# Graph attention layer with ELU, residual addition and layer normalization

A Trainium2 kernel in raw Bass, and a series of changes to it. Each change is traced through the code, then its result is given.

The kernel first projects `x` into `vals`, derives the per-node factors `gamma` and `beta` from the attention vectors, and keeps the column mean of the projection for rows without neighbours. It then runs 16 groups of 512 rows, each over 16 chunks of four 128-node tiles: the sync engine loads adjacency into `adj_ring`, the scalar engine turns it into `edge_ring`, the vector engine forms `wgt_ring`, and the tensor engine accumulates numerator and denominator in four PSUM banks. All three rings have four slots, and the semaphores `s_adj`, `s_edge`, `s_wgt` and `s_used` pass each slot on and hand it back. Two halves of PSUM alternate between groups, so the vector and scalar engines finish one group (division, ELU, residual, normalization) between the weight sweeps of the next. `x_t` is staged in the memory of `wgt_ring` before the first weights overwrite it.

## The reference

~~~python
import numpy as np
import jax
import jax.numpy as jnp
def _softmax(x, axis=-1):
    return jax.nn.softmax(x, axis=axis)
def _gelu(x):
    return jax.nn.gelu(x, approximate=True)
def _silu(x):
    return jax.nn.silu(x)
def _sigmoid(x):
    return jax.nn.sigmoid(x)
def _layernorm(x, axis=-1, eps=1e-05):
    m = jnp.mean(x, axis=axis, keepdims=True)
    v = jnp.var(x, axis=axis, keepdims=True)
    return (x - m) / jnp.sqrt(v + eps)
def _scatter_add(tgt, idx, src, axis=0):
    return tgt.at[idx].add(src)
def _segment_sum(src, seg, n):
    return jax.ops.segment_sum(src, seg, n)
kernel_name = 'mk_adj_resnorm_d1_adj_r2_75c012'
def setup_inputs(seed: int=0):
    np.random.seed(seed)
    _w = jnp.asarray
    def _rec_inputs():
        import jax
        import jax.numpy as jnp
        _gk = jax.random.key(seed)
        x = 0.0002279 + 0.9999 * jax.random.normal(jax.random.fold_in(_gk, 1), (8192, 128), jnp.float32)
        _a = jax.random.bernoulli(jax.random.fold_in(_gk, 2), 0.000488281, (8192, 8192))
        adj = _a.astype(jnp.int32)
        return (x, adj)
    x, adj = _rec_inputs()
    def _L0_gnn_setup():
        import jax, jax.numpy as jnp
        import numpy as np
        N = 4096
        IN_F = 128
        OUT_F = 128
        ALPHA = 0.2
        NEG_FILL = -9000000000000000.0
        key = jax.random.key(seed)
        k_adj, k_h, k_w, k_a = jax.random.split(key, 4)
        adj = jax.random.randint(k_adj, (N, N), 0, 2, dtype=jnp.int32)
        h = jax.random.normal(k_h, (N, IN_F), dtype=jnp.float32)
        W = jax.random.normal(k_w, (IN_F, OUT_F), dtype=jnp.float32) * (2.0 / (IN_F + OUT_F)) ** 0.5
        a = jax.random.normal(k_a, (2 * OUT_F, 1), dtype=jnp.float32) * (2.0 / (2 * OUT_F + 1)) ** 0.5
        return {'adj': adj, 'h': h, 'W': W, 'a': a}
    _L0_gnn_all = _L0_gnn_setup()
    _L0_gnn_in = {k: v for k, v in _L0_gnn_all.items() if k in ('W', 'a')}
    del _L0_gnn_all
    return {'x': x, 'adj': adj, 'L0_gnn_W': _L0_gnn_in['W'], 'L0_gnn_a': _L0_gnn_in['a']}
def reference(x, adj, L0_gnn_W, L0_gnn_a):
    import jax
    import jax.numpy as jnp
    def _L0_gnn_ref(adj, h, W, a):
        import jax, jax.numpy as jnp
        import numpy as np
        N = 4096
        IN_F = 128
        OUT_F = 128
        ALPHA = 0.2
        NEG_FILL = -9000000000000000.0
        Wh = h @ W
        Wh1 = Wh @ a[:OUT_F, :]
        Wh2 = Wh @ a[OUT_F:, :]
        e = jax.nn.leaky_relu(Wh1 + Wh2.T, ALPHA)
        attention = jnp.where(adj > 0, e, jnp.float32(NEG_FILL))
        attention = jax.nn.softmax(attention, axis=1)
        h_prime = attention @ Wh
        return jax.nn.elu(h_prime)
    x = _layernorm(x + _L0_gnn_ref(adj, x, L0_gnn_W, L0_gnn_a), axis=-1)
    return x
_drawn_inputs = setup_inputs
def setup_inputs(seed=0):
    import zlib
    import numpy as np
    out = dict(_drawn_inputs(seed))
    spreads = {}
    factors = {}
    for name, (base, spread) in spreads.items():
        noise = np.random.default_rng([zlib.crc32(name.encode()), seed]).standard_normal(out[name].shape)
        drawn = base * np.exp(spread * noise) if base else spread * noise
        out[name] = jnp.asarray(drawn.astype(out[name].dtype))
    for name, factor in factors.items():
        out[name] = (out[name] * factor).astype(out[name].dtype)
    return out
~~~

## The kernel

This version passes the check below.

~~~python
from contextlib import ExitStack
import concourse.bass as bass
from concourse import mybir
ALU = mybir.AluOpType
ACT = mybir.ActivationFunctionType
AX = mybir.AxisListType
F32 = mybir.dt.float32
BF16 = mybir.dt.bfloat16
I32 = mybir.dt.int32
RMAX = bass.bass_isa.ReduceOp.max
P = 128
ALPHA = 0.2
EPS = 1e-05
def gat_norm(nc, adj_t, x_t, x, w, w_t, a_t, out):
    N, F = x.shape
    JT = N // P
    IT = 4
    GW = IT * P
    G = N // GW
    CJ = adj_t.shape[2] // GW
    C = JT // CJ
    R = 4
    SW = C // R
    FV = F + 1
    FX = F + 2
    XD = 8
    XA = 2
    FOLDS = [512, 256, 128]
    WH_BANKS = [0, 2, 5]
    BANK = 512
    HALF = 2
    with ExitStack() as ctx:
        def sb(name, shape, dt=F32):
            return ctx.enter_context(nc.sbuf_tensor(name, shape, dt))
        def sem(name):
            return ctx.enter_context(nc.semaphore(name))
        adj_ring = sb("adj_ring", [P, R, CJ, GW], I32)
        edge_ring = sb("edge_ring", [P, R, CJ, GW], BF16)
        wgt_ring = sb("wgt_ring", [P, R, CJ, GW])
        gamma = sb("gamma", [P, 2, GW])
        gamma_rows = sb("gamma_rows", [JT, P])
        vals = sb("vals", [P, JT, FX])
        beta = sb("beta", [P, JT])
        clip = sb("clip", [P, JT])
        w_ext = sb("w_ext", [P, FX])
        w_tr = sb("w_tr", [P, F])
        a_sb = sb("a_sb", [P, 2])
        wa1 = sb("wa1", [P, P])
        ident = sb("ident", [P, P])
        ones = sb("ones", [1, P])
        tmax_p = sb("tmax_p", [P, 1])
        tmax_1 = sb("tmax_1", [1, 1])
        tmax = sb("tmax", [P, 3])
        eps_sb = sb("eps_sb", [P, 1])
        xfold = sb("xfold", [P, XA + N // XD])
        xsum = sb("xsum", [P, 1])
        xmean = sb("xmean", [P, P])
        wh_mean = sb("wh_mean", [P, 1, F])
        x_in = sb("x_in", [P, IT, F])
        lone = sb("lone", [P, IT, 1])
        den = sb("den", [P, IT, 1])
        rden = sb("rden", [P, IT, 1])
        agg = sb("agg", [P, IT, F])
        unif = sb("unif", [P, IT, F])
        neg = sb("neg", [P, IT, F])
        expd = sb("expd", [P, IT, F])
        res = sb("res", [P, IT, F])
        stats = sb("stats", [P, IT, 6])
        mdif = sb("mdif", [P, IT, 1])
        msum = sb("msum", [P, IT, 1])
        vsum = sb("vsum", [P, IT, 1])
        mean = sb("mean", [P, IT, 1])
        sdev = sb("sdev", [P, IT, 1])
        rstd = sb("rstd", [P, IT, 1])
        y_out = sb("y_out", [P, IT, F])
        psum = ctx.enter_context(nc.psum_tensor("psum", [P, 8, BANK], F32))
        gamma_dram = nc.dram_tensor("gamma_dram", [JT, P], F32, kind="Internal").ap()
        gamma_groups = gamma_dram.rearrange("(g t) p -> g (t p)", t=IT)
        xt_flat = wgt_ring[:, :, :, :].rearrange("p r q i -> p (r q i)")
        XC = N // XD
        SLOT = CJ * GW
        s_small = sem("s_small")
        s_xt = [sem(f"s_xt{r}") for r in range(XD)]
        s_adj = [sem(f"s_adj{r}") for r in range(R)]
        s_const = sem("s_const")
        s_id0 = sem("s_id0")
        s_ident = sem("s_ident")
        s_wa = sem("s_wa")
        s_wasb = sem("s_wasb")
        s_wh = sem("s_wh")
        s_wh_dve = sem("s_wh_dve")
        s_wh_act = sem("s_wh_act")
        s_s0 = sem("s_s0")
        s_clip = sem("s_clip")
        s_clip_t = sem("s_clip_t")
        s_gamma0 = sem("s_gamma0")
        s_gamma_row = sem("s_gamma_row")
        s_gamma_st = sem("s_gamma_st")
        s_gamma = sem("s_gamma")
        s_tp = sem("s_tp")
        s_tpt = sem("s_tpt")
        s_t1 = sem("s_t1")
        s_tb = sem("s_tb")
        s_tmax = sem("s_tmax")
        s_beta = sem("s_beta")
        s_vals = sem("s_vals")
        s_xs = sem("s_xs")
        s_xs_act = sem("s_xs_act")
        s_xsum = sem("s_xsum")
        s_mean = sem("s_mean")
        s_edge = sem("s_edge")
        s_wgt = sem("s_wgt")
        s_used = sem("s_used")
        s_bank = [sem(f"s_bank{p}") for p in range(2)]
        s_epi = sem("s_epi")
        s_neg_h = sem("s_neg_h")
        s_exp = sem("s_exp")
        s_var = sem("s_var")
        s_sd = sem("s_sd")
        s_rstd = sem("s_rstd")
        s_xin = sem("s_xin")
        s_xused = sem("s_xused")
        s_y = sem("s_y")
        s_out = sem("s_out")
        s_last = [sem(f"s_last{k}") for k in range(2)]
        s_half = sem("s_half")
        s_yfree = sem("s_yfree")
        x_rows = x.rearrange("(g t p) f -> g p t f", t=IT, p=P)
        out_rows = out.rearrange("(g t p) f -> g p t f", t=IT, p=P)
        def wh_banks(b):
            first = WH_BANKS[b % len(WH_BANKS)]
            return psum[:, first:first + 2, 0:HALF * FX]
        block = ctx.enter_context(nc.Block())
        @block.sync
        def _(sp):
            sp.dma_start(w_tr[:, :], w_t).then_inc(s_small, 16)
            sp.dma_start(a_sb[:, :], a_t).then_inc(s_small, 16)
            sp.dma_start(w_ext[:, 0:F], w).then_inc(s_small, 16)
            for r in range(XD):
                sp.dma_start(xt_flat[:, r * XC:(r + 1) * XC], x_t[:, r * XC:(r + 1) * XC]).then_inc(s_xt[r], 16)
            for r in range(R):
                sp.dma_start(adj_ring[:, r].rearrange("p q i -> p (q i)"), adj_t[r]).then_inc(s_adj[r], 16)
            with sp.Fori(1, G * SW) as k:
                for r in range(R):
                    sp.wait_ge(s_edge, k * R + (r + 1 - R))
                    sp.dma_start(adj_ring[:, r].rearrange("p q i -> p (q i)"),
                                 adj_t[bass.ds(k * R + r, 1)].rearrange("o p n -> (o p) n")).then_inc(s_adj[r], 16)
        @block.gpsimd
        def _(pool):
            nc.gpsimd.memset(ident[:, :], 0.0).then_inc(s_id0, 1)
            pool.wait_ge(s_id0, 1)
            nc.gpsimd.affine_select(out=ident[:, :], in_=ident[:, :], compare_op=ALU.not_equal, fill=1.0, base=0,
                                    pattern=[[-1, P]], channel_multiplier=1).then_inc(s_ident, 1)
            pool.sem_inc(s_yfree, 1)
            fold = xfold[:, XA:XA + XC]
            pool.wait_ge(s_xt[XA], 16)
            pool.wait_ge(s_xt[XA + 1], 16)
            nc.gpsimd.tensor_tensor(fold, xt_flat[:, XA * XC:(XA + 1) * XC], xt_flat[:, (XA + 1) * XC:(XA + 2) * XC],
                                    ALU.add).then_inc(s_xs, 1)
            for k in range(XA + 2, XD):
                pool.wait_ge(s_xt[k], 16)
                pool.wait_ge(s_xs, k - XA - 1)
                nc.gpsimd.tensor_tensor(fold, fold, xt_flat[:, k * XC:(k + 1) * XC], ALU.add).then_inc(s_xs, 1)
            for k, half in enumerate(FOLDS):
                pool.wait_ge(s_xs, XD - XA - 1 + k)
                nc.gpsimd.tensor_tensor(fold[:, 0:half], fold[:, 0:half], fold[:, half:2 * half],
                                        ALU.add).then_inc(s_xs, 1)
            pool.dma_start(x_in[:, :, :], x_rows[0]).then_inc(s_xin, 16)
            pool.wait_ge(s_gamma_row, 1)
            pool.dma_start(gamma_dram, gamma_rows[:, :]).then_inc(s_gamma_st, 16)
            pool.wait_ge(s_gamma_st, 16)
            pool.dma_start(gamma[:, 1, :], gamma_groups[1].partition_broadcast(P)).then_inc(s_gamma, 16)
            def load_x(g):
                pool.wait_ge(s_xused, g)
                rows = x_rows[g] if isinstance(g, int) else x_rows[bass.ds(g, 1)].rearrange("o p t f -> (o p) t f")
                pool.dma_start(x_in[:, :, :], rows).then_inc(s_xin, 16)
            def stored(g):
                pool.wait_ge(s_out, g * 16 + 16)
                pool.sem_inc(s_yfree, 1)
            with pool.Fori(0, G // 2 - 1) as m:
                for par in range(2):
                    load_x(m * 2 + (par + 1))
                    pool.dma_start(gamma[:, par, :], gamma_groups[bass.ds(m * 2 + (par + 2), 1)].rearrange(
                        "o n -> (o n)").partition_broadcast(P)).then_inc(s_gamma, 16)
                    stored(m * 2 + par)
            load_x(G - 1)
            stored(G - 2)
        @block.scalar
        def _(act):
            def edges(c, r, first=False):
                act.wait_ge(s_adj[r], c * 16 + 16)
                if not first:
                    act.wait_ge(s_wgt, c * R + (r + 1 - R))
                nc.scalar.activation(edge_ring[:, r].rearrange("p q i -> p (q i)"),
                                     adj_ring[:, r].rearrange("p q i -> p (q i)"), ACT.Relu).then_inc(s_edge, 1)
            for b in range(1, JT // 4, 2):
                act.wait_ge(s_wh, b + 1)
                nc.scalar.copy(vals[:, 4 * b:4 * b + 4, :].rearrange("p (k h) f -> p k (h f)", h=HALF),
                               wh_banks(b)).then_inc(s_wh_act, 1)
                if b // 2 < XA:
                    act.wait_ge(s_xt[b // 2], 16)
                    nc.scalar.activation(edge_ring[:, R - 1 - b // 2].rearrange("p q i -> p (q i)")[:, 0:XC],
                                         xt_flat[:, b // 2 * XC:(b // 2 + 1) * XC], ACT.Copy,
                                         accum_out=xfold[:, b // 2:b // 2 + 1]).then_inc(s_xs_act, 1)
            edges(0, 0, True)
            act.wait_ge(s_tmax, 3)
            nc.scalar.activation(beta[:, :], vals[:, :, F], ACT.Exp, bias=tmax[:, 1:2],
                                 scale=1 - ALPHA).then_inc(s_beta, 1)
            act.wait_ge(s_beta, 1)
            nc.scalar.activation(vals[:, :, F], vals[:, :, F], ACT.Exp, bias=tmax[:, 2:3],
                                 scale=ALPHA).then_inc(s_beta, 1)
            act.wait_ge(s_clip, 1)
            nc.scalar.activation(gamma[:, 0, :], gamma[:, 0, :], ACT.Exp, scale=-(1 - ALPHA)).then_inc(s_gamma0, 1)
            act.wait_ge(s_clip_t, 1)
            nc.scalar.activation(gamma_rows[:, :], psum[0:JT, 6, 0:P], ACT.Exp,
                                 scale=-(1 - ALPHA)).then_inc(s_gamma_row, 1)
            act.wait_ge(s_xs_act, XA)
            for r in range(1, R):
                edges(0, r, True)
            with act.Fori(1, SW) as k:
                for r in range(R):
                    edges(k, r)
            def exp_h(n, ts=slice(0, IT)):
                act.wait_ge(s_neg_h, n + 1)
                nc.scalar.activation(expd[:, ts, :], neg[:, ts, :], ACT.Exp).then_inc(s_exp, 1)
            def sqrt_var(n, ts=slice(0, IT)):
                act.wait_ge(s_var, n + 1)
                nc.scalar.activation(sdev[:, ts, :], vsum[:, ts, :], ACT.Sqrt, bias=eps_sb[:, :],
                                     scale=1.0 / F).then_inc(s_sd, 1)
            with act.Fori(0, G - 1) as g:
                for sweep in range(SW):
                    for r in range(R):
                        edges((g + 1) * SW + sweep, r)
                    if sweep == 0:
                        exp_h(g)
                    if sweep == 1:
                        sqrt_var(g)
                act.wait_ge(s_y, g + 1)
                act.dma_start(out_rows[bass.ds(g, 1)].rearrange("o p t f -> (o p) t f"), y_out[:, :, :]
                              ).then_inc(s_out, 16)
            halves = [slice(0, IT // 2), slice(IT // 2, IT)]
            for k, ts in enumerate(halves):
                exp_h(G - 1 + k, ts)
            for k, ts in enumerate(halves):
                sqrt_var(G - 1 + k, ts)
            for k, ts in enumerate(halves):
                act.wait_ge(s_y, G + k)
                act.dma_start(out_rows[G - 1][:, ts, :], y_out[:, ts, :]).then_inc(s_last[k], 16)
            act.wait_ge(s_out, 16 * (G - 1))
            act.wait_ge(s_last[0], 16)
            act.wait_ge(s_last[1], 16)
        @block.vector
        def _(dve):
            nc.vector.memset(eps_sb[:, :], EPS).then_inc(s_const, 1)
            nc.vector.memset(ones[:, :], 1.0).then_inc(s_const, 1)
            dve.wait_ge(s_wa, 1)
            nc.vector.tensor_copy(w_ext[:, F:F + 1], psum[:, 4, 1:2]).then_inc(s_wasb, 1)
            nc.vector.tensor_copy(w_ext[:, F + 1:FX], psum[:, 4, 0:1]).then_inc(s_wasb, 1)
            nc.vector.tensor_copy(wa1[:, :], psum[:, 4, 0:1].to_broadcast([P, P])).then_inc(s_wasb, 1)
            for b in range(0, JT // 4, 2):
                dve.wait_ge(s_wh, b + 1)
                nc.vector.tensor_copy(vals[:, 4 * b:4 * b + 4, :].rearrange("p (k h) f -> p k (h f)", h=HALF),
                                      wh_banks(b)).then_inc(s_wh_dve, 1)
            dve.wait_ge(s_wh_dve, JT // 8)
            dve.wait_ge(s_wh_act, JT // 8)
            nc.vector.tensor_reduce(tmax_p[:, :], vals[:, :, F], AX.X, ALU.max).then_inc(s_tp, 1)
            dve.wait_ge(s_tpt, 1)
            nc.vector.tensor_reduce(tmax_1[:, :], psum[0:1, 6, 0:P], AX.X, ALU.max).then_inc(s_t1, 1)
            dve.wait_ge(s_tb, 1)
            nc.vector.tensor_scalar(tmax[:, 1:2], psum[:, 4, 0:1], -(1 - ALPHA), None, ALU.mult).then_inc(s_tmax, 1)
            nc.vector.tensor_scalar(tmax[:, 2:3], psum[:, 4, 0:1], -ALPHA, None, ALU.mult).then_inc(s_tmax, 1)
            nc.vector.tensor_copy(tmax[:, 0:1], psum[:, 4, 0:1]).then_inc(s_tmax, 1)
            dve.wait_ge(s_tmax, 3)
            dve.wait_ge(s_s0, 1)
            nc.vector.tensor_scalar(gamma[:, 0, :], psum[:, 7, :], tmax[:, 0:1], 0.0,
                                    ALU.add, ALU.max).then_inc(s_clip, 1)
            nc.vector.tensor_scalar(clip[:, :], vals[:, :, F + 1], tmax[:, 0:1], 0.0,
                                    ALU.add, ALU.max).then_inc(s_clip, 1)
            dve.wait_ge(s_xs_act, XA)
            dve.wait_ge(s_xs, XD - XA - 1 + len(FOLDS))
            nc.vector.tensor_reduce(xsum[:, :], xfold[:, 0:XA + FOLDS[-1]], AX.X, ALU.add).then_inc(s_xsum, 1)
            dve.wait_ge(s_xsum, 1)
            nc.vector.tensor_scalar(xmean[:, :], xsum[:, 0:1].to_broadcast([P, P]), 1.0 / N, None,
                                    ALU.mult).then_inc(s_xsum, 1)
            dve.wait_ge(s_beta, 2)
            def weights(g, par, sweep):
                for r in range(R):
                    c = g * C + sweep * R + r
                    if isinstance(g, int) and g == 0:
                        jts = slice((sweep * R + r) * CJ, (sweep * R + r + 1) * CJ)
                        nc.vector.tensor_tensor(vals[:, jts, 0:F], vals[:, jts, 0:F],
                                                vals[:, jts, F:F + 1].to_broadcast([P, CJ, F]),
                                                ALU.mult).then_inc(s_vals, 1)
                        dve.wait_ge(s_gamma0, 1)
                    dve.wait_ge(s_edge, c + 1)
                    dve.wait_ge(s_used, c + 1)
                    for q in range(CJ):
                        jt = (sweep * R + r) * CJ + q
                        op = nc.vector.scalar_tensor_tensor(
                            out=wgt_ring[:, r, q, :], in0=gamma[:, par, :], scalar=beta[:, jt:jt + 1], in1=edge_ring[:, r, q, :],
                            op0=ALU.max, op1=ALU.min)
                    op.then_inc(s_wgt, 1)
            HEAD_STEPS, BODY_STEPS = 6, 7
            STEPS = HEAD_STEPS + BODY_STEPS
            def attended(n, e0, bank_free, par, ts=slice(0, IT)):
                b0, k = 4 * par, ts.stop - ts.start
                num = psum[:, b0 + ts.start:b0 + ts.stop, 0:F]
                dps = psum[:, b0 + ts.start:b0 + ts.stop, F:FV]
                nc.vector.tensor_scalar(lone[:, ts, :], dps, 0.0, None, ALU.is_equal).then_inc(s_epi, 1)
                dve.wait_ge(s_epi, e0 + 1)
                nc.vector.tensor_tensor(den[:, ts, :], dps, lone[:, ts, :], ALU.add).then_inc(s_epi, 1)
                nc.vector.tensor_tensor(unif[:, ts, :], wh_mean[:, :, :].to_broadcast([P, k, F]),
                                        lone[:, ts, :].to_broadcast([P, k, F]), ALU.mult).then_inc(s_epi, 1)
                dve.wait_ge(s_epi, e0 + 3)
                nc.vector.reciprocal(rden[:, ts, :], den[:, ts, :]).then_inc(s_epi, 1)
                dve.wait_ge(s_epi, e0 + 4)
                nc.vector.tensor_tensor(agg[:, ts, :], num, rden[:, ts, :].to_broadcast([P, k, F]),
                                        ALU.mult).then_inc(s_bank[par], 1)
                dve.wait_ge(s_bank[par], bank_free)
                nc.vector.tensor_tensor(agg[:, ts, :], agg[:, ts, :], unif[:, ts, :], ALU.add).then_inc(s_epi, 1)
                dve.wait_ge(s_epi, e0 + 5)
                nc.vector.tensor_scalar(neg[:, ts, :], agg[:, ts, :], 0.0, None, ALU.min).then_inc(s_neg_h, 1)
                nc.vector.tensor_scalar(agg[:, ts, :], agg[:, ts, :], 0.0, -1.0, ALU.max, ALU.add).then_inc(s_epi, 1)
                dve.wait_ge(s_epi, e0 + 6)
                nc.vector.tensor_tensor(agg[:, ts, :], agg[:, ts, :], x_in[:, ts, :], ALU.add).then_inc(s_xused, 1)
            def residual(n, e0, ts=slice(0, IT)):
                dve.wait_ge(s_xused, n + 1)
                dve.wait_ge(s_exp, n + 1)
                nc.vector.tensor_tensor(res[:, ts, :], agg[:, ts, :], expd[:, ts, :], ALU.add).then_inc(s_epi, 1)
                dve.wait_ge(s_epi, e0 + 1)
                for t in range(ts.start, ts.stop):
                    op = nc.vector.bn_stats(stats[:, t, :], res[:, t, :])
                op.then_inc(s_epi, 1)
                dve.wait_ge(s_epi, e0 + 2)
                nc.vector.tensor_tensor(mdif[:, ts, :], stats[:, ts, 1:2], stats[:, ts, 4:5],
                                        ALU.subtract).then_inc(s_epi, 1)
                nc.vector.tensor_tensor(msum[:, ts, :], stats[:, ts, 1:2], stats[:, ts, 4:5],
                                        ALU.add).then_inc(s_epi, 1)
                nc.vector.tensor_tensor(vsum[:, ts, :], stats[:, ts, 2:3], stats[:, ts, 5:6],
                                        ALU.add).then_inc(s_epi, 1)
                dve.wait_ge(s_epi, e0 + 5)
                nc.vector.scalar_tensor_tensor(out=mdif[:, ts, :], in0=mdif[:, ts, :], scalar=F / 4,
                                               in1=mdif[:, ts, :], op0=ALU.mult, op1=ALU.mult).then_inc(s_epi, 1)
                nc.vector.tensor_scalar(mean[:, ts, :], msum[:, ts, :], 0.5, None, ALU.mult).then_inc(s_epi, 1)
                dve.wait_ge(s_epi, e0 + 7)
                nc.vector.tensor_tensor(vsum[:, ts, :], vsum[:, ts, :], mdif[:, ts, :], ALU.add).then_inc(s_var, 1)
            def normed(n, ts=slice(0, IT)):
                dve.wait_ge(s_sd, n + 1)
                nc.vector.reciprocal(rstd[:, ts, :], sdev[:, ts, :]).then_inc(s_rstd, 1)
                dve.wait_ge(s_rstd, n + 1)
                for t in range(ts.start, ts.stop):
                    op = nc.vector.tensor_scalar(y_out[:, t, :], res[:, t, :], mean[:, t, 0:1], rstd[:, t, 0:1],
                                                 ALU.subtract, ALU.mult)
                op.then_inc(s_y, 1)
            def group(g, before, half, par):
                dve.wait_ge(s_gamma, g * 16)
                weights(g, par, 0)
                dve.wait_ge(s_used, g * C + R)
                dve.wait_ge(s_xin, g * 16)
                attended(before, before * STEPS, half + 2, 1 - par)
                weights(g, par, 1)
                residual(before, before * STEPS + HEAD_STEPS)
                weights(g, par, 2)
                dve.wait_ge(s_yfree, g)
                normed(before)
                weights(g, par, 3)
            weights(0, 0, 0)
            dve.wait_ge(s_mean, 1)
            nc.vector.tensor_copy(wh_mean[:, 0, :], psum[:, 4, 0:F]).then_inc(s_bank[1], 1)
            for sweep in range(1, SW):
                weights(0, 0, sweep)
            with dve.Fori(0, G // 2 - 1) as m:
                group(m * 2 + 1, m * 2, m, 1)
                group(m * 2 + 2, m * 2 + 1, m, 0)
            group(G - 1, G - 2, G // 2 - 1, 1)
            halves = [slice(0, IT // 2), slice(IT // 2, IT)]
            e0 = (G - 1) * STEPS
            dve.wait_ge(s_xin, G * 16)
            dve.wait_ge(s_half, G)
            for k, ts in enumerate(halves):
                if k:
                    dve.wait_ge(s_used, G * C + R)
                attended(G - 1 + k, e0 + k * HEAD_STEPS, G // 2 + 1 + k, 1, ts)
            for k, ts in enumerate(halves):
                residual(G - 1 + k, e0 + 2 * HEAD_STEPS + k * BODY_STEPS, ts)
            dve.wait_ge(s_yfree, G)
            for k, ts in enumerate(halves):
                normed(G - 1 + k, ts)
        @block.tensor
        def _(pe):
            pe.wait_ge(s_small, 48)
            nc.tensor.matmul(psum[:, 4, 0:2], w_tr[:, :], a_sb[:, :], start=True, stop=True).then_inc(s_wa, 1)
            pe.wait_ge(s_wasb, 3)
            for b in range(JT // 4):
                if b % 2 == 0:
                    pe.wait_ge(s_xt[b // 2], 16)
                if b >= len(WH_BANKS):
                    last = b - len(WH_BANKS)
                    pe.wait_ge([s_wh_dve, s_wh_act][last % 2], last // 2 + 1)
                for q in range(4):
                    jt = 4 * b + q
                    op = nc.tensor.matmul(wh_banks(b)[:, q // HALF, (q % HALF) * FX:(q % HALF + 1) * FX],
                                          xt_flat[:, jt * P:(jt + 1) * P], w_ext[:, :], start=True, stop=True)
                op.then_inc(s_wh, 1)
            nc.tensor.matmul(psum[:, 7, :], wa1[:, :], xt_flat[:, 0:GW], start=True, stop=True).then_inc(s_s0, 1)
            pe.wait_ge(s_ident, 1)
            pe.wait_ge(s_tp, 1)
            nc.tensor.transpose(psum[0:1, 6, 0:P], tmax_p[:, :], ident[:, :]).then_inc(s_tpt, 1)
            pe.wait_ge(s_const, 2)
            pe.wait_ge(s_t1, 1)
            nc.tensor.matmul(psum[:, 4, 0:1], ones[:, :], tmax_1[:, :], start=True, stop=True).then_inc(s_tb, 1)
            pe.sem_inc(s_bank[0], 1)
            pe.wait_ge(s_clip, 2)
            nc.tensor.transpose(psum[0:JT, 6, 0:P], clip[:, :], ident[:, :]).then_inc(s_clip_t, 1)
            pe.wait_ge(s_xsum, 2)
            nc.tensor.matmul(psum[:, 4, 0:F], xmean[:, :], w_ext[:, 0:F], start=True, stop=True).then_inc(s_mean, 1)
            pe.sem_inc(s_used, R)
            def product(par, r, q, t, jt):
                return nc.tensor.matmul(psum[:, 4 * par + t, 0:FV], wgt_ring[:, r, q, t * P:(t + 1) * P],
                                        vals[:, jt, 0:FV], start=(jt == 0), stop=(jt == JT - 1))
            def products(g, par):
                for n in range(C - 1):
                    pe.wait_ge(s_wgt, g * C + (n + 1))
                    for q in range(CJ):
                        for t in range(IT):
                            op = product(par, n % R, q, t, n * CJ + q)
                    op.then_inc(s_used, 1)
                pe.wait_ge(s_wgt, g * C + C)
                for t in range(IT):
                    for q in range(CJ):
                        op = product(par, (C - 1) % R, q, t, (C - 1) * CJ + q)
                    if t == IT // 2 - 1:
                        op.then_inc(s_half, 1)
                op.then_inc(s_used, 1)
            with pe.Fori(0, G // 2) as m:
                for par in range(2):
                    pe.wait_ge(s_bank[par], m + 1)
                    products(m * 2 + par, par)
def kernel(x, adj, L0_gnn_W, L0_gnn_a):
    import numpy as np
    import concourse.bacc as bacc
    from concourse.bass_utils import run_bass_kernel_spmd
    x = np.ascontiguousarray(x)
    adj = np.asarray(adj)
    w = np.ascontiguousarray(L0_gnn_W)
    n = x.shape[0]
    rows, tiles = 512, 4
    adj_t = adj.reshape(n // rows, rows, n // (tiles * 128), tiles, 128).transpose(0, 2, 4, 3, 1)
    arrays = {
        "adj_t": np.ascontiguousarray(adj_t).reshape(-1, 128, tiles * rows),
        "x_t": np.ascontiguousarray(x.T),
        "x": x,
        "w": w,
        "w_t": np.ascontiguousarray(w.T),
        "a_t": np.ascontiguousarray(np.asarray(L0_gnn_a).reshape(2, -1).T),
    }
    nc = bacc.Bacc("TRN2", target_bir_lowering=False, num_devices=1)
    args = [nc.dram_tensor(k, v.shape, mybir.dt.from_np(v.dtype), kind="ExternalInput").ap()
            for k, v in arrays.items()]
    out = nc.dram_tensor("out", x.shape, F32, kind="ExternalOutput").ap()
    gat_norm(nc, *args, out)
    r = run_bass_kernel_spmd(nc, [arrays], core_ids=[0])
    return r.results[0]["out"]
~~~

## The check

Each version is built for the chip and then run in the instruction-level simulator with its race detector on. The run must end, and the outputs must be finite and agree with the reference within bounds. A version can fail by a data race (a PSUM bank conflict among them), a semaphore race, a deadlock, NaN or inf, wrong values, a read of memory that it has not written, or a refusal by the build. The simulator fills memory that was never written with NaN and refuses most reads of bytes that still belong to an earlier tile.

## Change 1, to the kernel above

~~~diff
--- before.py
+++ after.py
@@ -419,7 +419,7 @@
                 return nc.tensor.matmul(psum[:, 4 * par + t, 0:FV], wgt_ring[:, r, q, t * P:(t + 1) * P],
                                         vals[:, jt, 0:FV], start=(jt == 0), stop=(jt == JT - 1))
             def products(g, par):
-                for n in range(C - 1):
+                for n in range(C - 2):
                     pe.wait_ge(s_wgt, g * C + (n + 1))
                     for q in range(CJ):
                         for t in range(IT):
@@ -427,11 +427,12 @@
                     op.then_inc(s_used, 1)
                 pe.wait_ge(s_wgt, g * C + C)
                 for t in range(IT):
-                    for q in range(CJ):
-                        op = product(par, (C - 1) % R, q, t, (C - 1) * CJ + q)
+                    for n in range(C - 2, C):
+                        for q in range(CJ):
+                            op = product(par, n % R, q, t, n * CJ + q)
                     if t == IT // 2 - 1:
                         op.then_inc(s_half, 1)
-                op.then_inc(s_used, 1)
+                op.then_inc(s_used, 2)
             with pe.Fori(0, G // 2) as m:
                 for par in range(2):
                     pe.wait_ge(s_bank[par], m + 1)
~~~

The change moves chunk `C - 2` of each group into the closing tile-by-tile loop of `products`, which now ends with one `s_used` increment of 2. Two things are to be checked: whether `weights` can produce chunk `C - 1` before `s_used` counts chunk `C - 2`, and whether every `s_used` and `s_half` wait is still met only after the reads it stands for.

`pe.sem_inc(s_used, R)` grants four credits, so `dve.wait_ge(s_used, c + 1)` admits chunk `c` once `c - 3` chunks are counted. Inside a group, chunks 14 and 15 need 11 and 12. The shortened loop counts 14, chunks 0 to 13, before the tensor engine reaches `pe.wait_ge(s_wgt, g * C + C)`. Both remaining chunks can be produced, and that wait is met.

The Trainium skill's PSUM page has matmuls complete in program order. The increment of 2 sits on the last matmul, behind every read of chunks 14 and 15, and the group total stays 14 + 2 = 16. The next group's chunks 0 and 1 reuse the slots of chunks 12 and 13, counted in the loop. Its chunks 2 and 3 need 15 and 16 counts, so they wait for the increment of 2, as does `dve.wait_ge(s_used, g * C + R)`.

`s_half` fires after `t = 1` has taken `jt` up to 63, so two banks are finished while only the banks of `t` 2 and 3 are still written. Each bank receives `jt` 0 to 63 once, with `start` at 0.

Verdict: it passes the check.

Result: the version passed the check.

## Change 2, on top of change 1

~~~diff
--- before.py
+++ after.py
@@ -214,7 +214,6 @@
             act.wait_ge(s_clip_t, 1)
             nc.scalar.activation(gamma_rows[:, :], psum[0:JT, 6, 0:P], ACT.Exp,
                                  scale=-(1 - ALPHA)).then_inc(s_gamma_row, 1)
-            act.wait_ge(s_xs_act, XA)
             for r in range(1, R):
                 edges(0, r, True)
             with act.Fori(1, SW) as k:
~~~

The change deletes the scalar engine's `act.wait_ge(s_xs_act, XA)`, which stood between the `gamma_rows` exponential and the `edges(0, r, True)` calls. Two things are to be checked: whether the remaining waits order the `ACT.Copy` outputs in `edge_ring` slots 2 and 3 before the `ACT.Relu` writes there, and whether `xfold` is complete when the vector engine reduces it into `xsum`.

Slot 3 receives the `ACT.Copy` output at `b = 1` and slot 2 the one at `b = 3`; slot 1 receives none. Six `vals` copies follow on the same engine, and the one for `b = 15` brings `s_wh_act` to 8. ScalarE's queue is strict FIFO and that increment fires on completion, so the value 8 stands for everything queued in front of it, both `ACT.Copy` activations included.

A chain of handoffs carries this back to the scalar engine. The vector engine waits for 8 and raises `s_tp`; the tensor engine answers with `s_tpt`; the vector engine raises `s_t1`; the tensor engine raises `s_tb`. Only then do three vector operations bring `s_tmax` to 3. The scalar engine passes `act.wait_ge(s_tmax, 3)` before `beta`, and so before the `ACT.Relu` writes to slots 2 and 3.

`xfold` columns 0 and 1 come with the two `s_xs_act` increments, and `dve.wait_ge(s_xs_act, XA)` asks for 2. The folded part needs `s_xs` at 5 + 3 = 8, and the gpsimd engine makes 1 + 4 + 3 increments. Both waits stand in front of the reduction into `xsum`.

Verdict: it passes the check.

Result: the version passed the check.

## Change 3, to the kernel above

~~~diff
--- before.py
+++ after.py
@@ -419,7 +419,7 @@
                 return nc.tensor.matmul(psum[:, 4 * par + t, 0:FV], wgt_ring[:, r, q, t * P:(t + 1) * P],
                                         vals[:, jt, 0:FV], start=(jt == 0), stop=(jt == JT - 1))
             def products(g, par):
-                for n in range(C - 1):
+                for n in range(C - 2):
                     pe.wait_ge(s_wgt, g * C + (n + 1))
                     for q in range(CJ):
                         for t in range(IT):
~~~

The change shortens the chunk loop in `products` from `C - 1` to `C - 2` passes and leaves the closing loop over chunk `C - 1` as it was. Two things are to be checked: whether every chunk of `wgt_ring` and `vals` is still multiplied into `psum` once per group, and whether `s_used` still rises by `C` per group, as the waits in `weights` and `group` assume.

The loop now takes chunks 0 to 13 and the closing loop takes chunk 15. Chunk 14, `jt` 56 to 59, is never multiplied into `psum`. That alone would give wrong sums, but outputs are compared only after the run ends.

`s_used` starts at `R` = 4 and rises by 14 + 1 = 15 per group, while `dve.wait_ge(s_used, c + 1)` assumes 16. One credit is lost per group, and three groups can absorb it. After groups 0 to 2, `s_used` is 4 + 45 = 49. In group 3, chunk `k` needs 48 + `k` + 1, that is `k` chunks of this group counted. Chunks 0 to 14 satisfy this one at a time, because the tensor engine consumes each as it appears, up to 14 in the loop.

Then `s_used` stands at 49 + 14 = 63. The vector engine, at chunk 15 with `c` = 63, waits for 64. The tensor engine has left its loop and waits at `pe.wait_ge(s_wgt, g * C + C)` for 64, while `s_wgt` is 63 because chunk 15 is not made. Each waits for the other's next increment, and the remaining engines stall behind them.

Verdict: it deadlocks.

Result: the version deadlocked.

~~~text
DeadlockException: Deadlock detected!
simulate(): machine quiescent with 46 timeline(s) still parked — deadlock:
  core 0 I-1868: parked on DeviceAcquire { device: Engine { engine: PE, component: WAIT_STAGE }, role: OTHER, parts: DeviceParts { mask: 65535, mode: 0 } }
  core 0 I-1868: parked on SemWait { wait: SyncWait { sync_type: semaphore, id: 140, ant_name: Some("s_wgt"), wait_mode: sem_ge_reg, wait_value: None, wait_reg: Some("PE_tmp_1865") }, receive_overhead_ns: 29 }
  core 0 I-1869: parked on DeviceAcquire { device: Engine { engine: PE, component: WAIT_STAGE }, role: OTHER, parts: DeviceParts { mask: 65535, mode: 0 } }
  core 0 I-1870: parked on DeviceAcquire { device: Engine { engine: PE, component: WAIT_STAGE }, role: OTHER, parts: DeviceParts { mask: 65535, mode: 0 } }
[cut]
~~~

## Change 4, on top of change 1

~~~diff
--- before.py
+++ after.py
@@ -419,7 +419,7 @@
                 return nc.tensor.matmul(psum[:, 4 * par + t, 0:FV], wgt_ring[:, r, q, t * P:(t + 1) * P],
                                         vals[:, jt, 0:FV], start=(jt == 0), stop=(jt == JT - 1))
             def products(g, par):
-                for n in range(C - 2):
+                for n in range(C - 1):
                     pe.wait_ge(s_wgt, g * C + (n + 1))
                     for q in range(CJ):
                         for t in range(IT):
~~~

The change lengthens the chunk loop in `products` from `C - 2` to `C - 1` passes, while the closing loop still covers chunks `C - 2` and `C - 1` and adds 2 to `s_used`. Two things are to be checked: whether each chunk enters the `psum` sums exactly once per group, and whether `s_used` never runs ahead of the `wgt_ring` slots actually released to `weights`.

The loop now runs `n` from 0 to 14, and the closing loop still runs `for n in range(C - 2, C)`, which is 14 and 15. Chunk 14, `jt` 56 to 59, is added to all four banks twice. Numerator and denominator are both wrong, but that would show only when the outputs are compared.

`s_used` starts at 4 and gains 15 + 2 = 17 per group against 16 chunks. In group 0 the loop's pass over chunk 14 brings it to 4 + 15 = 19, although the closing loop has yet to read that chunk again. In group 1, chunk 2 of the first sweep has `c` = 18, waits for `s_used` at 19, and writes `wgt_ring` slot 18 mod 4 = 2. Chunk 14 lies in that slot, since 14 mod 4 is 2.

The closing loop opens with `t = 0`, `n = 14`, `q = 0`, a read of slot 2, and returns to the slot for each later `t`. Its only `s_used` increment comes after all of them. Nothing orders the vector engine's `scalar_tensor_tensor` write to slot 2 behind these reads, so the two race.

Verdict: it fails with a data race.

Result: the version failed with a data race.

~~~text
RaceCondition: Single-core race (core 0)
WRITE(wgt_ring) without proper synchronization with prior op READ(wgt_ring) which is PE instruction #311, but this WRITE is only synchronized with PE instructions through #310.
Prior Instruction I-1597 :  PE Matmult wait:S[s_wgt]>=R[PE_tmp_1594] out=[dt.float32@psum_set:[[4096, 128], [1, 129]]] in=[dt.float32@vals_set+7280:[[8320, 128], [1, 129]], dt.float32@wgt_ring_set+4096:[[8192, 128], [1, 128]]] start_tensor_calc=False stop_tensor_calc=False tile_size=(128, 128) tile_position=(0, 0) 
[cut]
~~~
